# Interleaving the TensorE slot schedule and splitting the shared PSUM bank `ps_m` by columns

A Trainium2 kernel in raw Bass, reviewed for correctness before it was run.

## The reference

~~~python
import numpy as np
import jax
import jax.numpy as jnp
def _softmax(x, axis=-1):
    return jax.nn.softmax(x, axis=axis)
def _gelu(x):
    return jax.nn.gelu(x, approximate=True)
def _silu(x):
    return jax.nn.silu(x)
def _sigmoid(x):
    return jax.nn.sigmoid(x)
def _layernorm(x, axis=-1, eps=1e-05):
    m = jnp.mean(x, axis=axis, keepdims=True)
    v = jnp.var(x, axis=axis, keepdims=True)
    return (x - m) / jnp.sqrt(v + eps)
def _scatter_add(tgt, idx, src, axis=0):
    return tgt.at[idx].add(src)
def _segment_sum(src, seg, n):
    return jax.ops.segment_sum(src, seg, n)
kernel_name = 'mk_adj_preln_d1_adj_r2_7d6f76'
def setup_inputs(seed: int=0):
    np.random.seed(seed)
    _w = jnp.asarray
    def _rec_inputs():
        import jax
        import jax.numpy as jnp
        _gk = jax.random.key(seed)
        x = -0.0005963 + 1.001 * jax.random.normal(jax.random.fold_in(_gk, 1), (64, 128, 384), jnp.float32)
        _a = jax.random.bernoulli(jax.random.fold_in(_gk, 2), 0.03125, (64, 128, 128))
        adj = _a
        return (x, adj)
    x, adj = _rec_inputs()
    def _L0_gnn_setup():
        import jax, jax.numpy as jnp
        import numpy as np
        ATT_HEAD = 12
        IN_DIM = 384
        OUT_DIM = IN_DIM // ATT_HEAD
        LEAKY_ALPHA = 0.2
        B, N = (8, 256)
        key = jax.random.key(seed)
        ks = jax.random.split(key, 8)
        feat_in = jax.random.normal(ks[0], (B, N, IN_DIM), dtype=jnp.float32)
        adj = jax.random.randint(ks[1], (B, N, N), 0, 2) > 0
        lim_W = float(np.sqrt(6.0 / (IN_DIM + OUT_DIM)))
        W = jax.random.uniform(ks[2], (ATT_HEAD, IN_DIM, OUT_DIM), minval=-lim_W, maxval=lim_W, dtype=jnp.float32)
        b = jnp.zeros((OUT_DIM,), dtype=jnp.float32)
        lim_w = float(np.sqrt(6.0 / (OUT_DIM + 1)))
        w_src = jax.random.uniform(ks[3], (ATT_HEAD, OUT_DIM, 1), minval=-lim_w, maxval=lim_w, dtype=jnp.float32)
        w_dst = jax.random.uniform(ks[4], (ATT_HEAD, OUT_DIM, 1), minval=-lim_w, maxval=lim_w, dtype=jnp.float32)
        std_H = float(np.sqrt(2.0 / (IN_DIM + IN_DIM)))
        H_w = jax.random.normal(ks[5], (IN_DIM, IN_DIM), dtype=jnp.float32) * std_H
        H_b = jax.random.normal(ks[6], (IN_DIM,), dtype=jnp.float32) * 0.01
        return {'feat_in': feat_in, 'adj': adj, 'W': W, 'b': b, 'w_src': w_src, 'w_dst': w_dst, 'H_w': H_w, 'H_b': H_b}
    _L0_gnn_all = _L0_gnn_setup()
    _L0_gnn_in = {k: v for k, v in _L0_gnn_all.items() if k in ('W', 'b', 'w_src', 'w_dst', 'H_w', 'H_b')}
    del _L0_gnn_all
    return {'x': x, 'adj': adj, 'L0_gnn_W': _L0_gnn_in['W'], 'L0_gnn_b': _L0_gnn_in['b'], 'L0_gnn_w_src': _L0_gnn_in['w_src'], 'L0_gnn_w_dst': _L0_gnn_in['w_dst'], 'L0_gnn_H_w': _L0_gnn_in['H_w'], 'L0_gnn_H_b': _L0_gnn_in['H_b']}
def reference(x, adj, L0_gnn_W, L0_gnn_b, L0_gnn_w_src, L0_gnn_w_dst, L0_gnn_H_w, L0_gnn_H_b):
    import jax
    import jax.numpy as jnp
    def _L0_gnn_ref(feat_in, adj, W, b, w_src, w_dst, H_w, H_b):
        import jax, jax.numpy as jnp
        import numpy as np
        ATT_HEAD = 12
        IN_DIM = 384
        OUT_DIM = IN_DIM // ATT_HEAD
        LEAKY_ALPHA = 0.2
        B, N = (8, 256)
        h = jnp.einsum('bnd,ade->bane', feat_in, W)
        th = jnp.tanh(h)
        attn_src = jnp.einsum('bane,aeo->bano', th, w_src)
        attn_dst = jnp.einsum('bane,aeo->bano', th, w_dst)
        attn = attn_src + jnp.swapaxes(attn_dst, 2, 3)
        attn = jnp.where(attn >= 0, attn, LEAKY_ALPHA * attn)
        mask = ~adj[:, None, :, :]
        attn = jnp.where(mask, jnp.float32(-999.0), attn)
        attn = jax.nn.softmax(attn, axis=-1)
        feat_out = jnp.einsum('banm,bame->bane', attn, h) + b
        feat_out = jnp.swapaxes(feat_out, 1, 2).reshape(feat_in.shape[0], feat_in.shape[1], -1)
        feat_out = jax.nn.elu(feat_out)
        gate = jax.nn.sigmoid(feat_in @ H_w.T + H_b)
        return gate * feat_out + (1.0 - gate) * feat_in
    h = jnp.maximum(_layernorm(x, axis=-1), 0.0)
    x = x + _L0_gnn_ref(h, adj, L0_gnn_W, L0_gnn_b, L0_gnn_w_src, L0_gnn_w_dst, L0_gnn_H_w, L0_gnn_H_b)
    return x
_drawn_inputs = setup_inputs
def setup_inputs(seed=0):
    import zlib
    import numpy as np
    out = dict(_drawn_inputs(seed))
    spreads = {'L0_gnn_b': (0.0, 0.1)}
    factors = {'L0_gnn_w_src': 3.24, 'L0_gnn_H_b': 34.149}
    for name, (base, spread) in spreads.items():
        noise = np.random.default_rng([zlib.crc32(name.encode()), seed]).standard_normal(out[name].shape)
        drawn = base * np.exp(spread * noise) if base else spread * noise
        out[name] = jnp.asarray(drawn.astype(out[name].dtype))
    for name, factor in factors.items():
        out[name] = (out[name] * factor).astype(out[name].dtype)
    return out
~~~

## The kernel before

This version passed the check below.

~~~python
from contextlib import ExitStack
import concourse.bass as bass
from concourse import mybir
F32 = mybir.dt.float32
BF16 = mybir.dt.bfloat16
F16 = mybir.dt.float16
ALU = mybir.AluOpType
ACT = mybir.ActivationFunctionType
AX = mybir.AxisListType
P = 128
NB = 64
D = 384
H = 12
E = D // H
KC = D // P
DG = 4
GB = 2
RING = 8
GR = RING // GB
LAG = 3
EPS = 1e-5
LEAKY = 0.2
UG = 3
UNITS = H // UG
SLOTS = 9
NK = 4 * H
EXW = NK + 1
W_, Q_, R_, U_ = (slice(i * H, (i + 1) * H) for i in range(4))
WS = 64.0
CAP = 1e13
DEG = -200.0
def build(nc, x, adjT, W, b, w_src, w_dst, HwT, H_b, out):
    with ExitStack() as ctx:
        def sb(name, shape, dt=F32):
            return ctx.enter_context(nc.sbuf_tensor(name, shape, dt))
        def bank(name):
            return ctx.enter_context(nc.psum_tensor(name, [P, 512], F32))
        def sem(name):
            return ctx.enter_context(nc.semaphore(name))
        W_sb = sb("W_sb", [P, 2, KC, D])
        W_hi = sb("W_hi", [P, 2, KC, D], F16)
        W_lo = sb("W_lo", [P, 2, KC, D], F16)
        ident = sb("ident", [P, P])
        ident_bf = sb("ident_bf", [P, P], BF16)
        ones_bf = sb("ones_bf", [P, P], BF16)
        deg_bf = sb("deg_bf", [P, 1], BF16)
        head_rows = sb("head_rows", [P, UG])
        minus_half = sb("minus_half", [P, 1])
        minus_one = sb("minus_one", [P, 1])
        dst_cols = sb("dst_cols", [P, KC * H])
        src_cols = sb("src_cols", [P, KC * H])
        proj = sb("proj", [P, KC, NK])
        BW = NK + 2 * D
        bias_row = sb("bias_row", [1, BW])
        bias_rest = sb("bias_rest", [1, BW])
        bias_part = sb("bias_part", [1, 3, BW], BF16)
        bias_tab = sb("bias_tab", [P, BW], BF16)
        warm = sb("warm", [P, 1])
        dst_row = sb("dst_row", [1, D])
        b_row = sb("b_row", [1, E])
        D_row = sb("D_row", [1, H])
        x_in = sb("x_in", [P, RING, D])
        adj_in = sb("adj_in", [P, RING, P], adjT.dtype)
        adj_bf = sb("adj_bf", [P, RING, P], BF16)
        adj_m = sb("adj_m", [P, RING, P])
        bn6 = sb("bn6", [P, 2, 6])
        mv = sb("mv", [P, RING, 2])
        veps = sb("veps", [P, RING, 1])
        rstd = sb("rstd", [P, RING, 1])
        nbias = sb("nbias", [P, RING, 1])
        h = sb("h", [P, RING, D])
        xh = sb("xh", [P, RING, D])
        hT_hi = sb("hT_hi", [P, 2, D], F16)
        hT_lo = sb("hT_lo", [P, 2, D], F16)
        th = sb("th", [P, 2, D])
        thT = sb("thT", [P, 2, D])
        gate = sb("gate", [P, RING, D])
        ex = sb("ex", [P, RING, EXW])
        uhv = sb("uhv", [P, RING, H * (E + 1)])
        Ew = sb("Ew", [P, UNITS, UG * P])
        rden = sb("rden", [P, H])
        f1 = sb("f1", [P, 2, D])
        ef = sb("ef", [P, 2, D])
        o_sb = sb("o_sb", [P, RING, D])
        rest = sb("rest", [P, 3, GB * H])
        parts = sb("parts", [P, 3, 3, GB * H], BF16)
        ind12 = sb("ind12", [P, GB * H], BF16)
        vtab = sb("vtab", [P, GB * P], BF16)
        rtab = sb("rtab", [P, GB * P], BF16)
        vT = sb("vT", [P, 2, UG, GB * P], BF16)
        rT = sb("rT", [P, 2, GB * P], BF16)
        ps_T = bank("ps_T")
        ps_hv = [bank("ps_hv0"), bank("ps_hv1")]
        ps_g = bank("ps_g")
        ps_m = bank("ps_m")
        ps_X = [bank("ps_X0"), bank("ps_X1")]
        ps_o = bank("ps_o")
        tab_ps = ps_m[:, :].bitcast(BF16)
        pool_passed = sem("pool_passed")
        dve_passed = sem("dve_passed")
        sp_passed = sem("sp_passed")
        x_here = [sem("x_here0"), sem("x_here1")]
        adj_here = [sem("adj_here0"), sem("adj_here1")]
        weights_here = sem("weights_here")
        rows_here = sem("rows_here")
        proj_here = sem("proj_here")
        biases_here = sem("biases_here")
        zeroed = sem("zeroed")
        idents = sem("idents")
        const_step = sem("const_step")
        consts = sem("consts")
        bias_parts_step = sem("bias_parts_step")
        bias_parts = sem("bias_parts")
        bn_done = sem("bn_done")
        stats_done = sem("stats_done")
        pool_step = sem("pool_step")
        norm_ready = sem("norm_ready")
        h_ready = sem("h_ready")
        xh_ready = sem("xh_ready")
        hT_made = sem("hT_made")
        hi_ready = sem("hi_ready")
        lo_ready = sem("lo_ready")
        w_hi_ready = sem("w_hi_ready")
        w_lo_ready = sem("w_lo_ready")
        hv_made = sem("hv_made")
        th_ready = sem("th_ready")
        gate_made = sem("gate_made")
        gate_ready = sem("gate_ready")
        thT_made = sem("thT_made")
        thT_ready = sem("thT_ready")
        sd_made = sem("sd_made")
        ex_ready = sem("ex_ready")
        hvb_made = sem("hvb_made")
        uhv_ready = sem("uhv_ready")
        ucol_ready = sem("ucol_ready")
        adj_cast = sem("adj_cast")
        deg_made = sem("deg_made")
        adj_ready = sem("adj_ready")
        r_capped = sem("r_capped")
        r_ready = sem("r_ready")
        tab_step = sem("tab_step")
        tab_ready = sem("tab_ready")
        tabT_made = sem("tabT_made")
        tabT_ready = sem("tabT_ready")
        X_made = sem("X_made")
        E_ready = sem("E_ready")
        o_made = sem("o_made")
        den_ready = sem("den_ready")
        f_ready = sem("f_ready")
        ef_ready = sem("ef_ready")
        mix_step = sem("mix_step")
        o_ready = sem("o_ready")
        stored = [sem("stored0"), sem("stored1")]
        def need(eng, s, value):
            if not isinstance(value, int) or value > 0:
                eng.wait_ge(s, value)
        def settle(eng, passed):
            eng.sem_inc(passed, 1)
        def live(n):
            return not isinstance(n, int) or 0 <= n < NB
        def every_slot(eng, slot, ahead={}):
            for k in range(-2, RING):
                if k in ahead:
                    ahead[k]()
                slot(0, k)
            with eng.Fori(1, NB // RING - 1) as it:
                for k in range(RING):
                    slot(it, k)
            for k in range(RING + LAG + 1):
                slot(NB // RING - 1, k)
        x_v = x.rearrange("(q b) p d -> q p b d", b=DG)
        a_v = adjT.rearrange("(q b) j i -> q j b i", b=DG)
        o_v = out.rearrange("(q b) p d -> q p b d", b=DG)
        NQ = NB // DG
        block = ctx.enter_context(nc.Block())
        @block.sync
        def _(sp):
            def load(q, par, n):
                need(sp, xh_ready, n - RING)
                if not isinstance(q, int):
                    settle(sp, sp_passed)
                need(sp, adj_cast, (q - 1) * (DG // GB))
                if not isinstance(q, int):
                    settle(sp, sp_passed)
                g = slice(par * DG, par * DG + DG)
                sp.dma_start(x_in[:, g, :], x_v[q]).then_inc(x_here[par], 16)
                sp.dma_start(adj_in[:, g, :], a_v[q]).then_inc(adj_here[par], 16)
            def store(q, par, n):
                sp.wait_ge(o_ready, n)
                settle(sp, sp_passed)
                g = slice(par * DG, par * DG + DG)
                sp.dma_start(o_v[q], o_sb[:, g, :]).then_inc(stored[par], 16)
            load(0, 0, DG)
            for t in range(KC):
                sp.dma_start(W_sb[:, 0, t, :], W[t * P:(t + 1) * P, :]).then_inc(weights_here, 16)
                sp.dma_start(W_sb[:, 1, t, :], HwT[t * P:(t + 1) * P, :]).then_inc(weights_here, 16)
            load(1, 1, 2 * DG)
            sp.wait_ge(bias_parts, 1)
            for p in range(3):
                sp.dma_start(bias_tab[p:p + 1, :], bias_part[:, p, :]).then_inc(biases_here, 16)
            load(2, 0, 3 * DG)
            load(3, 1, 4 * DG)
            with sp.Fori(0, NQ // 2 - 2) as it:
                for par in range(2):
                    store(it * 2 + par, par, (it * 2 + par + 1) * DG)
                    load(it * 2 + par + 4, par, (it * 2 + par + 5) * DG)
            for q in range(NQ - 4, NQ):
                store(q, q % 2, (q + 1) * DG)
            for par in range(2):
                sp.wait_ge(stored[par], 16 * (NQ // 2))
        @block.gpsimd
        def _(pool):
            pool.memset(minus_half[:, :], -0.5).then_inc(const_step, 1)
            pool.memset(ident[:, :], 0.0).then_inc(const_step, 1)
            pool.wait_ge(const_step, 2)
            pool.affine_select(out=ident[:, :], in_=ident[:, :], compare_op=ALU.not_equal, fill=1.0, base=0,
                               pattern=[[-1, P]], channel_multiplier=1).then_inc(idents, 1)
            pool.wait_ge(idents, 1)
            pool.tensor_copy(ident_bf[:, :], ident[:, :]).then_inc(idents, 1)
            def slot(it, k):
                n = it * RING + k
                n1, n2 = n + 1, n + 2
                r1, r2 = (k + 1) % RING, (k + 2) % RING
                if live(n - 1):
                    rl = (k - 1) % RING
                    pool.wait_ge(ex_ready, n)
                    need(pool, o_made, (n - RING) * UNITS)
                    settle(pool, pool_passed)
                    pool.tensor_scalar(uhv[:, rl, E:H * (E + 1):E + 1], ex[:, rl, U_], WS, 0.0, ALU.mult,
                                       ALU.add).then_inc(ucol_ready, 1)
                if k % GB == 0 and live(n - GB):
                    tables(it * GR + k // GB - 1, (k // GB - 1) % GR)
                if live(n2):
                    pool.wait_ge(stats_done, n2 + 1)
                    need(pool, h_ready, n2 + 1 - RING)
                    settle(pool, pool_passed)
                    pool.tensor_scalar(veps[:, r2, :], mv[:, r2, 1:2], EPS, None, ALU.add).then_inc(pool_step, 1)
                    pool.wait_ge(pool_step, n2 * 2 + 1)
                    pool.tensor_tensor(rstd[:, r2, :], veps[:, r2, :], minus_half[:, :], ALU.pow)\
                        .then_inc(pool_step, 1)
                    pool.wait_ge(pool_step, n2 * 2 + 2)
                    settle(pool, pool_passed)
                    pool.tensor_scalar(nbias[:, r2, :], mv[:, r2, 0:1], rstd[:, r2, :], -1.0, ALU.mult,
                                       ALU.mult).then_inc(norm_ready, 1)
                if k % GB == GB - 1 and live(n1):
                    q, par = it * GR + (k + 1) // GB, (k + 1) // GB % GR
                    g = slice(par * GB, par * GB + GB)
                    pool.wait_ge(adj_here[(k + 1) // DG % 2], (it + (k + 1) // RING + 1) * 16)
                    need(pool, adj_ready, q + 1 - GR)
                    need(pool, sd_made, (q + 1 - GR) * GB)
                    settle(pool, pool_passed)
                    pool.tensor_copy(adj_bf[:, g, :], adj_in[:, g, :]).then_inc(adj_cast, 1)
                if live(n1):
                    pool.wait_ge(h_ready, n1 + 1)
                    need(pool, o_ready, n1 + 1 - RING)
                    pool.tensor_tensor(xh[:, r1, :], x_in[:, r1, :], h[:, r1, :], ALU.add).then_inc(xh_ready, 1)
            def tables(q, par):
                g = slice(par * GB, par * GB + GB)
                exg = ex[:, g, 0:3 * H].rearrange("p b (k a) -> p k b a", k=3)
                def kinds(t):
                    return t.rearrange("p k (b a) -> p k b a", b=GB)
                steps = [q * 4]
                def step(ins):
                    ins.then_inc(tab_step, 1)
                    steps[0] = steps[0] + 1
                    pool.wait_ge(tab_step, steps[0])
                    settle(pool, pool_passed)
                pool.wait_ge(r_ready, q + 1)
                need(pool, tabT_made, q)
                settle(pool, pool_passed)
                for kd in range(3):
                    last = pool.tensor_copy(kinds(parts[:, 0])[:, kd], exg[:, kd])
                step(last)
                for kd in range(3):
                    last = pool.tensor_tensor(kinds(rest)[:, kd], exg[:, kd], kinds(parts[:, 0])[:, kd],
                                              ALU.subtract)
                step(last)
                step(pool.tensor_copy(parts[:, 1], rest[:, :, :]))
                pool.tensor_copy(ind12[:, :].rearrange("p (b a) -> p b a", b=GB),
                                 ex[:, g, NK:NK + 1].broadcast_to((P, GB, H)))
                step(pool.tensor_tensor(parts[:, 2], rest[:, :, :], parts[:, 1], ALU.subtract))
                def table(t):
                    return t[:, :].rearrange("p (c s) -> p c s", s=32)[:, :, 0:UG * SLOTS]\
                        .rearrange("p c (m s) -> p c m s", m=UG)
                def one(p, kd, count):
                    return parts[:, p, kd, :].rearrange("p (c m o) -> p c m o", m=UG, o=1)\
                        .broadcast_to((P, GB * UNITS, UG, count))
                def many(kd, count):
                    return parts[:, 0:count, kd, :].rearrange("p s (c m) -> p c m s", m=UG)
                V, R = table(vtab), table(rtab)
                W, Q, Rr = range(3)
                pool.tensor_copy(V[:, :, :, 0:3], one(0, W, 3))
                pool.tensor_copy(V[:, :, :, 3:5], one(1, W, 2))
                pool.tensor_copy(V[:, :, :, 5:6], one(2, W, 1))
                pool.tensor_copy(V[:, :, :, 6:9], many(Q, 3))
                pool.tensor_copy(R[:, :, :, 0:3], many(Rr, 3))
                pool.tensor_copy(R[:, :, :, 3:5], many(Rr, 2))
                pool.tensor_copy(R[:, :, :, 5:6], one(0, Rr, 1))
                pool.tensor_copy(R[:, :, :, 6:9], ind12[:, :].rearrange("p (c m o) -> p c m o", m=UG, o=1)
                                 .broadcast_to((P, GB * UNITS, UG, 3))).then_inc(tab_ready, 1)
            every_slot(pool, slot)
        @block.scalar
        def _(act):
            def slot(it, k):
                n = it * RING + k
                n1, c = n + 1, n - LAG - 1
                r0, r1 = k % RING, (k + 1) % RING
                if live(c):
                    p = (k - LAG - 1) % 2
                    act.wait_ge(f_ready, c + 1)
                    act.activation(ef[:, p, :], f1[:, p, :], ACT.Exp, bias=minus_one[:, :]).then_inc(ef_ready, 1)
                if live(n):
                    act.wait_ge(hv_made, n + 1)
                    need(act, thT_made, n - 1)
                    act.activation(th[:, k % 2, :], ps_hv[k % 2][:, 0:D], ACT.Tanh, scale=1.0 / WS)\
                        .then_inc(th_ready, 1)
                if live(n1):
                    act.wait_ge(norm_ready, n1 + 1)
                    need(act, mix_step, (n1 - RING) * 3 + 2)
                    need(act, xh_ready, n1 + 1 - RING)
                    need(act, hT_made, n1 + 1 - RING)
                    act.activation(h[:, r1, :], x_in[:, r1, :], ACT.Relu, bias=nbias[:, r1, :],
                                   scale=rstd[:, r1, :]).then_inc(h_ready, 1)
                if live(n):
                    act.wait_ge(thT_made, n + 1)
                    need(act, sd_made, n - 1)
                    act.copy(thT[:, k % 2, :], ps_T[:, 0:D]).then_inc(thT_ready, 1)
                    act.wait_ge(gate_made, n + 1)
                    need(act, mix_step, (n - RING) * 3 + 3)
                    act.activation(gate[:, r0, :], ps_g[:, 0:D], ACT.Tanh, scale=0.5 / WS).then_inc(gate_ready, 1)
                if live(n):
                    act.wait_ge(sd_made, n + 1)
                    need(act, tab_ready, it * GR + k // GB - GR + 1)
                    need(act, ucol_ready, n + 1 - RING)
                    need(act, uhv_ready, n + 1 - RING)
                    act.activation(ex[:, r0, :], ps_m[:, 0:EXW], ACT.Exp).then_inc(ex_ready, 1)
                if live(n1):
                    act.wait_ge(hT_made, n1 + 1)
                    need(act, gate_made, n1 - 1)
                    act.copy(hT_hi[:, (k + 1) % 2, :], ps_T[:, 0:D]).then_inc(hi_ready, 1)
                if k % GB == 0 and live(n - GB):
                    q, par = it * GR + k // GB - 1, (k // GB - 1) % 2
                    act.wait_ge(tabT_made, q + 1)
                    need(act, X_made, (q - 1) * GB * UNITS)
                    for m in range(UG):
                        act.mul(vT[:, par, m, :], tab_ps[:, 0:GB * P], head_rows[:, m:m + 1])
                    act.copy(rT[:, par, :], tab_ps[:, GB * P:2 * GB * P]).then_inc(tabT_ready, 1)
            act.dma_start(dst_row[:, :], w_dst.rearrange("a e o -> o (a e)")).then_inc(rows_here, 16)
            act.dma_start(b_row[:, :], b.rearrange("(o e) -> o e", o=1)).then_inc(rows_here, 16)
            act.dma_start(bias_row[:, NK:NK + D], H_b.rearrange("(o e) -> o e", o=1)).then_inc(rows_here, 16)
            act.wait_ge(zeroed, 2)
            for m in range(4):
                for cols, w in ((dst_cols, w_dst), (src_cols, w_src)):
                    act.dma_start(cols[E * m:E * m + E, m:m + 33:16],
                                  w.rearrange("(c m) e o -> m e (c o)", m=4)[m],
                                  allow_slow_non_contiguous=True).then_inc(proj_here, 16)
            act.wait_ge(const_step, 2)
            act.activation(warm[:, :], minus_half[:, :], ACT.Exp)
            def halve():
                act.wait_ge(weights_here, 32 * KC)
                for w in range(2):
                    for c in range(KC):
                        act.mul(W_hi[:, w, c, :], W_sb[:, w, c, :], WS).then_inc(w_hi_ready, 1)
                act.wait_ge(consts, 3)
            every_slot(act, slot, {0: halve})
        @block.vector
        def _(dve):
            dve.memset(dst_cols[:, :], 0.0).then_inc(zeroed, 1)
            dve.memset(src_cols[:, :], 0.0).then_inc(zeroed, 1)
            dve.memset(bias_tab[:, :], 0.0)
            dve.memset(ones_bf[:, :], 1.0)
            dve.memset(minus_one[:, :], -1.0)
            dve.memset(vtab[:, :], 0.0)
            dve.memset(rtab[:, :], 0.0)
            dve.memset(deg_bf[:, :], DEG).then_inc(consts, 1)
            def setup():
                dve.wait_ge(idents, 2)
                iv = ident[:, :].rearrange("p (g s) -> p g s", s=32)
                for m in range(UG):
                    last = dve.tensor_reduce(head_rows[:, m:m + 1], iv[:, :, SLOTS * m:SLOTS * m + SLOTS],
                                             AX.XY, ALU.add)
                last.then_inc(consts, 1)
                dve.wait_ge(rows_here, 48)
                dve.tensor_scalar(bias_row[:, NK:NK + D], bias_row[:, NK:NK + D], WS, None, ALU.mult)
                dve.tensor_reduce(D_row[:, :], dst_row[:, :].rearrange("p (a e) -> p a e", e=E), AX.X, ALU.add,
                                  apply_absolute_value=True).then_inc(bias_parts_step, 1)
                dve.tensor_scalar(bias_row[:, NK + D:BW].rearrange("p (a e) -> p a e", e=E),
                                  b_row[:, :].rearrange("p (o e) -> p o e", o=1).broadcast_to((1, H, E)),
                                  1.0, WS, ALU.add, ALU.mult)
                dve.wait_ge(bias_parts_step, 1)
                for cols, scale in ((W_, 1.0 - LEAKY), (Q_, 1.0), (R_, LEAKY - 1.0), (U_, -1.0)):
                    last = dve.tensor_scalar(bias_row[:, cols], D_row[:, :], scale, None, ALU.mult)
                last.then_inc(bias_parts_step, 1)
                dve.wait_ge(bias_parts_step, 2)
                dve.tensor_copy(bias_part[:, 0, :], bias_row[:, :]).then_inc(bias_parts_step, 1)
                dve.wait_ge(bias_parts_step, 3)
                dve.tensor_tensor(bias_rest[:, :], bias_row[:, :], bias_part[:, 0, :], ALU.subtract)\
                    .then_inc(bias_parts_step, 1)
                dve.wait_ge(bias_parts_step, 4)
                dve.tensor_copy(bias_part[:, 1, :], bias_rest[:, :]).then_inc(bias_parts_step, 1)
                dve.wait_ge(bias_parts_step, 5)
                dve.tensor_tensor(bias_part[:, 2, :], bias_rest[:, :], bias_part[:, 1, :], ALU.subtract)\
                    .then_inc(bias_parts, 1)
                dve.wait_ge(proj_here, 128)
                dv = dst_cols[:, :].rearrange("p (c a) -> p c a", a=H)
                sv = src_cols[:, :].rearrange("p (c a) -> p c a", a=H)
                for cols, w, scale in ((W_, dv, LEAKY - 1.0), (Q_, dv, -1.0), (R_, sv, LEAKY - 1.0), (U_, dv, 1.0)):
                    last = dve.tensor_scalar(proj[:, :, cols], w, scale, None, ALU.mult)
                last.then_inc(consts, 1)
            def setup_weights():
                for w in range(2):
                    for c in range(KC):
                        dve.wait_ge(w_hi_ready, KC * w + c + 1)
                        dve.scalar_tensor_tensor(out=W_lo[:, w, c, :], in0=W_sb[:, w, c, :], scalar=WS,
                                                 in1=W_hi[:, w, c, :], op0=ALU.mult, op1=ALU.subtract)\
                            .then_inc(w_lo_ready, 1)
            def weigh(it, k, u):
                m = it * RING + k - LAG
                rm = (k - LAG) % RING
                dve.wait_ge(X_made, m * UNITS + u + 1)
                need(dve, o_made, (m - 1) * UNITS + u + 1)
                dve.scalar_tensor_tensor(
                    out=Ew[:, u, :].rearrange("p (a i) -> p a i", a=UG),
                    in0=ps_X[u % 2][:, 0:UG * P].rearrange("p (a i) -> p a i", a=UG), scalar=1.0,
                    in1=adj_m[:, rm:rm + 1, :].broadcast_to((P, UG, P)), op0=ALU.max, op1=ALU.mult)\
                    .then_inc(E_ready, 1)
            def slot(it, k):
                n = it * RING + k
                n1, n2, m, c = n + 1, n + 2, n - LAG, n - LAG - 1
                r2, rc, pc = (k + 2) % RING, (k - LAG - 1) % RING, (k - LAG - 1) % 2
                ov = ps_o[:, 0:H * (E + 1)].rearrange("p (a e) -> p a e", a=H)
                if live(c):
                    dve.wait_ge(o_made, (c + 1) * UNITS)
                    need(dve, f_ready, c)
                    dve.reciprocal(rden[:, :].rearrange("p (a o) -> p a o", o=1), ov[:, :, E:E + 1])\
                        .then_inc(den_ready, 1)
                if live(c):
                    dve.wait_ge(den_ready, c + 1)
                    need(dve, o_ready, c - 1)
                    dve.tensor_tensor(
                        f1[:, pc, :].rearrange("p (a e) -> p a e", a=H), ov[:, :, 0:E],
                        rden[:, :].rearrange("p (a o) -> p a o", o=1).broadcast_to((P, H, E)),
                        ALU.mult).then_inc(f_ready, 1)
                if k % GB == 0 and live(n - 1):
                    q, par = it * GR + k // GB - 1, (k // GB - 1) % GR
                    g = slice(par * GB, par * GB + GB)
                    dve.wait_ge(deg_made, q + 1)
                    need(dve, E_ready, (q + 1 - GR) * GB * UNITS)
                    dve.scalar_tensor_tensor(out=adj_m[:, g, :],
                                             in0=ps_m[:, 0:GB * P].rearrange("p (b i) -> p b i", b=GB),
                                             scalar=0.0, in1=adj_bf[:, g, :], op0=ALU.is_equal, op1=ALU.add)\
                        .then_inc(adj_ready, 1)
                if live(n2):
                    par = (k + 2) // DG % 2
                    dve.wait_ge(x_here[par], (it + (k + 2) // RING + 1) * 16)
                    need(dve, stats_done, n2 - 1)
                    dve.bn_stats(bn6[:, k % 2, :], x_in[:, r2, :]).then_inc(bn_done, 1)
                if live(m):
                    if (k - LAG) % GB == 0:
                        dve.wait_ge(adj_ready, it * GR + (k - LAG) // GB + 1)
                    weigh(it, k, 0)
                    weigh(it, k, 1)
                if live(n - 1):
                    rl = (k - 1) % RING
                    dve.wait_ge(hvb_made, n)
                    dve.wait_ge(ex_ready, n)
                    need(dve, o_made, (n - RING) * UNITS)
                    dve.tensor_tensor(
                        uhv[:, rl, :].rearrange("p (a e) -> p a e", a=H)[:, :, 0:E],
                        ps_hv[(k - 1) % 2][:, 0:D].rearrange("p (a e) -> p a e", a=H),
                        ex[:, rl, U_].rearrange("p (a o) -> p a o", o=1).broadcast_to((P, H, E)),
                        ALU.mult).then_inc(uhv_ready, 1)
                if live(c):
                    dve.wait_ge(ef_ready, c + 1)
                    dve.scalar_tensor_tensor(out=f1[:, pc, :], in0=ef[:, pc, :], scalar=1.0, in1=f1[:, pc, :],
                                             op0=ALU.min, op1=ALU.max).then_inc(mix_step, 1)
                if live(n2):
                    dve.wait_ge(bn_done, n2 + 1)
                    need(dve, norm_ready, n2 + 1 - RING)
                    settle(dve, dve_passed)
                    dve.bn_aggr(mv[:, r2, :], bn6[:, k % 2, :]).then_inc(stats_done, 1)
                if live(c):
                    dve.wait_ge(mix_step, c * 3 + 1)
                    dve.scalar_tensor_tensor(out=f1[:, pc, :], in0=h[:, rc, :], scalar=1.0, in1=f1[:, pc, :],
                                             op0=ALU.add, op1=ALU.subtract).then_inc(mix_step, 1)
                if live(m):
                    weigh(it, k, 2)
                if live(m):
                    weigh(it, k, 3)
                if live(c):
                    dve.wait_ge(mix_step, c * 3 + 2)
                    dve.scalar_tensor_tensor(out=f1[:, pc, :], in0=gate[:, rc, :], scalar=1.0, in1=f1[:, pc, :],
                                             op0=ALU.add, op1=ALU.mult).then_inc(mix_step, 1)
                if live(c):
                    dve.wait_ge(mix_step, c * 3 + 3)
                    need(dve, stored[(k - LAG - 1) // DG % 2], (it + (k - LAG - 1) // RING) * 16)
                    dve.scalar_tensor_tensor(out=o_sb[:, rc, :], in0=f1[:, pc, :], scalar=-0.5,
                                             in1=xh[:, rc, :], op0=ALU.mult, op1=ALU.add).then_inc(o_ready, 1)
                if k % GB == GB - 1 and live(n):
                    q, par = it * GR + k // GB, k // GB % GR
                    r = ex[:, par * GB:par * GB + GB, R_]
                    ind = ex[:, par * GB:par * GB + GB, NK:NK + 1].broadcast_to((P, GB, H))
                    dve.wait_ge(ex_ready, n + 1)
                    dve.tensor_scalar(r, r, CAP, None, ALU.min).then_inc(r_capped, 1)
                    dve.wait_ge(r_capped, q + 1)
                    dve.scalar_tensor_tensor(out=r, in0=ind, scalar=0.0, in1=r, op0=ALU.is_equal,
                                             op1=ALU.mult).then_inc(r_ready, 1)
                if live(n1):
                    p1 = (k + 1) % 2
                    dve.wait_ge(hi_ready, n1 + 1)
                    dve.tensor_tensor(hT_lo[:, p1, :], ps_T[:, 0:D], hT_hi[:, p1, :], ALU.subtract)\
                        .then_inc(lo_ready, 1)
            every_slot(dve, slot, {-1: setup, 0: setup_weights})
        @block.tensor
        def _(pe):
            def transposes(src, dst_sem):
                for c in range(KC):
                    last = pe.transpose(ps_T[:, c * P:(c + 1) * P], src[:, c * P:(c + 1) * P], ident[:, :])
                last.then_inc(dst_sem, 1)
            def outer(it, k, u):
                m = it * RING + k - LAG
                par, b4 = (k - LAG) // GB % 2, (k - LAG) % GB
                cols = slice(b4 * P, b4 * P + P)
                need(pe, E_ready, m * UNITS + u - 1)
                for a in range(UG):
                    last = pe.matmul(ps_X[u % 2][:, a * P:(a + 1) * P], vT[32 * u:32 * u + 32, par, a, cols],
                                     rT[32 * u:32 * u + 32, par, cols], start=True, stop=True)
                last.then_inc(X_made, 1)
            def attend(it, k, u):
                m = it * RING + k - LAG
                rm = (k - LAG) % RING
                pe.wait_ge(E_ready, m * UNITS + u + 1)
                for a in range(UG):
                    cols = slice((u * UG + a) * (E + 1), (u * UG + a + 1) * (E + 1))
                    last = pe.matmul(ps_o[:, cols], Ew[:, u, a * P:(a + 1) * P], uhv[:, rm, cols],
                                     start=True, stop=True)
                last.then_inc(o_made, 1)
            def high(ps, w, p0):
                for c in range(KC):
                    pe.matmul(ps, hT_hi[:, p0, c * P:(c + 1) * P], W_hi[:, w, c, :],
                              start=(c == 0 and w == 0), stop=False)
                    pe.matmul(ps, hT_hi[:, p0, c * P:(c + 1) * P], W_lo[:, w, c, :], start=False, stop=False)
            def low(ps, w, p0, made):
                for c in range(KC):
                    last = pe.matmul(ps, hT_lo[:, p0, c * P:(c + 1) * P], W_hi[:, w, c, :], start=False,
                                     stop=(c == KC - 1))
                last.then_inc(made, 1)
            def slot(it, k):
                n = it * RING + k
                n1, m = n + 1, n - LAG
                r0, r1, p0 = k % RING, (k + 1) % RING, k % 2
                if live(n):
                    pe.wait_ge(hi_ready, n + 1)
                    need(pe, uhv_ready, n - 1)
                    high(ps_hv[p0][:, 0:D], 0, p0)
                    pe.wait_ge(lo_ready, n + 1)
                    low(ps_hv[p0][:, 0:D], 0, p0, hv_made)
                if live(m):
                    if (k - LAG) % GB == 0:
                        pe.wait_ge(tabT_ready, it * GR + (k - LAG) // GB + 1)
                    outer(it, k, 0)
                    outer(it, k, 1)
                if live(n):
                    need(pe, gate_ready, n)
                    pe.matmul(ps_g[:, 0:D], ones_bf[:, :], bias_tab[:, NK:NK + D], start=True, stop=False)
                    high(ps_g[:, 0:D], 1, p0)
                if live(m):
                    pe.wait_ge(uhv_ready, m + 1)
                    pe.wait_ge(ucol_ready, m + 1)
                    need(pe, f_ready, m)
                    attend(it, k, 0)
                    outer(it, k, 2)
                    outer(it, k, 3)
                if live(n):
                    pe.wait_ge(th_ready, n + 1)
                    transposes(th[:, p0], thT_made)
                if live(m):
                    attend(it, k, 1)
                if live(n):
                    low(ps_g[:, 0:D], 1, p0, gate_made)
                    pe.wait_ge(thT_ready, n + 1)
                    need(pe, ex_ready, n)
                    need(pe, adj_ready, it * GR + (k - 2) // GB + 1)
                    need(pe, tabT_ready, it * GR + (k - 1) // GB)
                    for c in range(KC):
                        pe.matmul(ps_m[:, 0:NK], thT[:, p0, c * P:(c + 1) * P], proj[:, c, :],
                                  start=(c == 0), stop=False)
                    pe.matmul(ps_m[:, 0:NK], ones_bf[:, :], bias_tab[:, 0:NK], start=False, stop=True)
                    if k % GB == 0:
                        pe.wait_ge(adj_cast, it * GR + k // GB + 1)
                    pe.matmul(ps_m[:, NK:EXW], adj_bf[:, r0, :], deg_bf[:, :], start=True, stop=True)\
                        .then_inc(sd_made, 1)
                    pe.matmul(ps_hv[p0][:, 0:D], ones_bf[:, :], bias_tab[:, NK + D:BW], start=False, stop=True,
                              skip_group_check=True).then_inc(hvb_made, 1)
                if live(m):
                    attend(it, k, 2)
                if live(n1):
                    pe.wait_ge(h_ready, n1 + 1)
                    need(pe, thT_ready, n1)
                    transposes(h[:, r1], hT_made)
                if k % GB == 0 and live(n - GB):
                    q = it * GR + k // GB - 1
                    pe.wait_ge(tab_ready, q + 1)
                    if live(n):
                        pe.wait_ge(ex_ready, n + 1)
                    need(pe, adj_ready, q + 1)
                    for t, tab in enumerate((vtab, rtab)):
                        for b4 in range(GB):
                            last = pe.transpose(tab_ps[:, (t * GB + b4) * P:(t * GB + b4 + 1) * P],
                                                tab[:, b4 * P:(b4 + 1) * P], ident_bf[:, :])
                    last.then_inc(tabT_made, 1)
                if k % GB == 1 and live(n):
                    par = k // GB % GR
                    pe.wait_ge(ex_ready, n + 1)
                    pe.matmul(ps_m[:, 0:GB * P], ones_bf[:, :], adj_bf[:, par * GB:par * GB + GB, :]
                              .rearrange("p b i -> p (b i)"), start=True, stop=True).then_inc(deg_made, 1)
                if live(m):
                    attend(it, k, 3)
            def weights():
                pe.wait_ge(consts, 3)
                pe.wait_ge(biases_here, 48)
                pe.wait_ge(w_lo_ready, 2 * KC)
            pe.wait_ge(idents, 2)
            every_slot(pe, slot, {0: weights})
def kernel(x, adj, L0_gnn_W, L0_gnn_b, L0_gnn_w_src, L0_gnn_w_dst, L0_gnn_H_w, L0_gnn_H_b):
    import numpy as np
    import concourse.bacc as bacc
    from concourse.bass_utils import run_bass_kernel_spmd
    arrays = {
        "x": np.ascontiguousarray(x),
        "adjT": np.ascontiguousarray(np.transpose(adj, (0, 2, 1))),
        "W": np.ascontiguousarray(np.transpose(L0_gnn_W, (1, 0, 2))).reshape(D, D),
        "b": np.ascontiguousarray(L0_gnn_b),
        "w_src": np.ascontiguousarray(L0_gnn_w_src),
        "w_dst": np.ascontiguousarray(L0_gnn_w_dst),
        "HwT": np.ascontiguousarray(np.transpose(L0_gnn_H_w)),
        "H_b": np.ascontiguousarray(L0_gnn_H_b),
    }
    nc = bacc.Bacc("TRN2", target_bir_lowering=False, num_devices=1)
    args = [nc.dram_tensor(name, a.shape, mybir.dt.from_np(a.dtype), kind="ExternalInput").ap()
            for name, a in arrays.items()]
    args.append(nc.dram_tensor("out", arrays["x"].shape, F32, kind="ExternalOutput").ap())
    build(nc, *args)
    r = run_bass_kernel_spmd(nc, [arrays], core_ids=[0])
    return r.results[0]["out"]
~~~

## The change

The change keeps TensorE busy by interleaving independent work: attention matmuls are mixed with gate matmuls and `th` transposes, and `h` transposes with the projection. Degree sums and transposed tables move to columns 128 to 383 of `ps_m`, away from the projection in columns 0 to 48, so they can be issued before the projection of the same slot. ScalarE makes `hT_hi` for the next batch before the exponential, so the next slot's `hv` matmuls can start sooner. Waits that the new order makes redundant are dropped.

~~~diff
--- before.py
+++ after.py
@@ -94,9 +94,10 @@
         ps_g = bank("ps_g")
         ps_m = bank("ps_m")
         ps_X = [bank("ps_X0"), bank("ps_X1")]
         ps_o = bank("ps_o")
-        tab_ps = ps_m[:, :].bitcast(BF16)
+        deg_ps = ps_m[:, P:P + GB * P]
+        tab_ps = deg_ps.bitcast(BF16)
         pool_passed = sem("pool_passed")
         dve_passed = sem("dve_passed")
         sp_passed = sem("sp_passed")
         x_here = [sem("x_here0"), sem("x_here1")]
@@ -327,18 +328,18 @@
                     act.copy(thT[:, k % 2, :], ps_T[:, 0:D]).then_inc(thT_ready, 1)
                     act.wait_ge(gate_made, n + 1)
                     need(act, mix_step, (n - RING) * 3 + 3)
                     act.activation(gate[:, r0, :], ps_g[:, 0:D], ACT.Tanh, scale=0.5 / WS).then_inc(gate_ready, 1)
+                if live(n1):
+                    act.wait_ge(hT_made, n1 + 1)
+                    need(act, gate_made, n1 - 1)
+                    act.copy(hT_hi[:, (k + 1) % 2, :], ps_T[:, 0:D]).then_inc(hi_ready, 1)
                 if live(n):
                     act.wait_ge(sd_made, n + 1)
                     need(act, tab_ready, it * GR + k // GB - GR + 1)
                     need(act, ucol_ready, n + 1 - RING)
                     need(act, uhv_ready, n + 1 - RING)
                     act.activation(ex[:, r0, :], ps_m[:, 0:EXW], ACT.Exp).then_inc(ex_ready, 1)
-                if live(n1):
-                    act.wait_ge(hT_made, n1 + 1)
-                    need(act, gate_made, n1 - 1)
-                    act.copy(hT_hi[:, (k + 1) % 2, :], ps_T[:, 0:D]).then_inc(hi_ready, 1)
                 if k % GB == 0 and live(n - GB):
                     q, par = it * GR + k // GB - 1, (k // GB - 1) % 2
                     act.wait_ge(tabT_made, q + 1)
                     need(act, X_made, (q - 1) * GB * UNITS)
@@ -446,9 +447,9 @@
                     g = slice(par * GB, par * GB + GB)
                     dve.wait_ge(deg_made, q + 1)
                     need(dve, E_ready, (q + 1 - GR) * GB * UNITS)
                     dve.scalar_tensor_tensor(out=adj_m[:, g, :],
-                                             in0=ps_m[:, 0:GB * P].rearrange("p (b i) -> p b i", b=GB),
+                                             in0=deg_ps.rearrange("p (b i) -> p b i", b=GB),
                                              scalar=0.0, in1=adj_bf[:, g, :], op0=ALU.is_equal, op1=ALU.add)\
                         .then_inc(adj_ready, 1)
                 if live(n2):
                     par = (k + 2) // DG % 2
@@ -512,12 +513,8 @@
                         .then_inc(lo_ready, 1)
             every_slot(dve, slot, {-1: setup, 0: setup_weights})
         @block.tensor
         def _(pe):
-            def transposes(src, dst_sem):
-                for c in range(KC):
-                    last = pe.transpose(ps_T[:, c * P:(c + 1) * P], src[:, c * P:(c + 1) * P], ident[:, :])
-                last.then_inc(dst_sem, 1)
             def outer(it, k, u):
                 m = it * RING + k - LAG
                 par, b4 = (k - LAG) // GB % 2, (k - LAG) % GB
                 cols = slice(b4 * P, b4 * P + P)
@@ -525,98 +522,112 @@
                 for a in range(UG):
                     last = pe.matmul(ps_X[u % 2][:, a * P:(a + 1) * P], vT[32 * u:32 * u + 32, par, a, cols],
                                      rT[32 * u:32 * u + 32, par, cols], start=True, stop=True)
                 last.then_inc(X_made, 1)
-            def attend(it, k, u):
+            def attend(it, k, a):
                 m = it * RING + k - LAG
-                rm = (k - LAG) % RING
-                pe.wait_ge(E_ready, m * UNITS + u + 1)
-                for a in range(UG):
-                    cols = slice((u * UG + a) * (E + 1), (u * UG + a + 1) * (E + 1))
-                    last = pe.matmul(ps_o[:, cols], Ew[:, u, a * P:(a + 1) * P], uhv[:, rm, cols],
-                                     start=True, stop=True)
-                last.then_inc(o_made, 1)
-            def high(ps, w, p0):
-                for c in range(KC):
-                    pe.matmul(ps, hT_hi[:, p0, c * P:(c + 1) * P], W_hi[:, w, c, :],
-                              start=(c == 0 and w == 0), stop=False)
-                    pe.matmul(ps, hT_hi[:, p0, c * P:(c + 1) * P], W_lo[:, w, c, :], start=False, stop=False)
-            def low(ps, w, p0, made):
-                for c in range(KC):
-                    last = pe.matmul(ps, hT_lo[:, p0, c * P:(c + 1) * P], W_hi[:, w, c, :], start=False,
-                                     stop=(c == KC - 1))
-                last.then_inc(made, 1)
+                rm, u, pos = (k - LAG) % RING, a // UG, a % UG
+                cols = slice(a * (E + 1), (a + 1) * (E + 1))
+                if pos == 0:
+                    pe.wait_ge(E_ready, m * UNITS + u + 1)
+                last = pe.matmul(ps_o[:, cols], Ew[:, u, pos * P:(pos + 1) * P], uhv[:, rm, cols],
+                                 start=True, stop=True)
+                if pos == UG - 1:
+                    last.then_inc(o_made, 1)
             def slot(it, k):
                 n = it * RING + k
                 n1, m = n + 1, n - LAG
                 r0, r1, p0 = k % RING, (k + 1) % RING, k % 2
+                hi = [hT_hi[:, p0, c * P:(c + 1) * P] for c in range(KC)]
+                lo = [hT_lo[:, p0, c * P:(c + 1) * P] for c in range(KC)]
+                hv, g = ps_hv[p0][:, 0:D], ps_g[:, 0:D]
                 if live(n):
                     pe.wait_ge(hi_ready, n + 1)
                     need(pe, uhv_ready, n - 1)
-                    high(ps_hv[p0][:, 0:D], 0, p0)
-                    pe.wait_ge(lo_ready, n + 1)
-                    low(ps_hv[p0][:, 0:D], 0, p0, hv_made)
+                    for c in range(KC):
+                        pe.matmul(hv, hi[c], W_hi[:, 0, c, :], start=(c == 0), stop=False)
+                        pe.matmul(hv, hi[c], W_lo[:, 0, c, :], start=False, stop=False)
                 if live(m):
                     if (k - LAG) % GB == 0:
                         pe.wait_ge(tabT_ready, it * GR + (k - LAG) // GB + 1)
                     outer(it, k, 0)
                     outer(it, k, 1)
                 if live(n):
+                    pe.wait_ge(lo_ready, n + 1)
+                    for c in range(KC):
+                        last = pe.matmul(hv, lo[c], W_hi[:, 0, c, :], start=False, stop=(c == KC - 1))
+                    last.then_inc(hv_made, 1)
+                if live(n):
                     need(pe, gate_ready, n)
-                    pe.matmul(ps_g[:, 0:D], ones_bf[:, :], bias_tab[:, NK:NK + D], start=True, stop=False)
-                    high(ps_g[:, 0:D], 1, p0)
+                    pe.matmul(g, ones_bf[:, :], bias_tab[:, NK:NK + D], start=True, stop=False)
                 if live(m):
                     pe.wait_ge(uhv_ready, m + 1)
                     pe.wait_ge(ucol_ready, m + 1)
                     need(pe, f_ready, m)
-                    attend(it, k, 0)
+                for c in range(KC):
+                    if live(n):
+                        pe.matmul(g, hi[c], W_hi[:, 1, c, :], start=False, stop=False)
+                    if live(m):
+                        attend(it, k, 2 * c)
+                    if live(n):
+                        pe.matmul(g, hi[c], W_lo[:, 1, c, :], start=False, stop=False)
+                    if live(m):
+                        attend(it, k, 2 * c + 1)
+                if live(m):
                     outer(it, k, 2)
                     outer(it, k, 3)
                 if live(n):
                     pe.wait_ge(th_ready, n + 1)
-                    transposes(th[:, p0], thT_made)
-                if live(m):
-                    attend(it, k, 1)
-                if live(n):
-                    low(ps_g[:, 0:D], 1, p0, gate_made)
-                    pe.wait_ge(thT_ready, n + 1)
-                    need(pe, ex_ready, n)
-                    need(pe, adj_ready, it * GR + (k - 2) // GB + 1)
-                    need(pe, tabT_ready, it * GR + (k - 1) // GB)
-                    for c in range(KC):
-                        pe.matmul(ps_m[:, 0:NK], thT[:, p0, c * P:(c + 1) * P], proj[:, c, :],
-                                  start=(c == 0), stop=False)
-                    pe.matmul(ps_m[:, 0:NK], ones_bf[:, :], bias_tab[:, 0:NK], start=False, stop=True)
-                    if k % GB == 0:
-                        pe.wait_ge(adj_cast, it * GR + k // GB + 1)
-                    pe.matmul(ps_m[:, NK:EXW], adj_bf[:, r0, :], deg_bf[:, :], start=True, stop=True)\
-                        .then_inc(sd_made, 1)
-                    pe.matmul(ps_hv[p0][:, 0:D], ones_bf[:, :], bias_tab[:, NK + D:BW], start=False, stop=True,
-                              skip_group_check=True).then_inc(hvb_made, 1)
-                if live(m):
-                    attend(it, k, 2)
-                if live(n1):
-                    pe.wait_ge(h_ready, n1 + 1)
-                    need(pe, thT_ready, n1)
-                    transposes(h[:, r1], hT_made)
+                for c in range(KC):
+                    if live(n):
+                        last = pe.transpose(ps_T[:, c * P:(c + 1) * P], th[:, p0, c * P:(c + 1) * P], ident[:, :])
+                        if c == KC - 1:
+                            last.then_inc(thT_made, 1)
+                    if live(m):
+                        attend(it, k, 2 * UG + c)
+                for c in range(KC):
+                    if live(n):
+                        last = pe.matmul(g, lo[c], W_hi[:, 1, c, :], start=False, stop=(c == KC - 1))
+                        if c == KC - 1:
+                            last.then_inc(gate_made, 1)
+                    if live(m):
+                        attend(it, k, 3 * UG + c)
                 if k % GB == 0 and live(n - GB):
                     q = it * GR + k // GB - 1
                     pe.wait_ge(tab_ready, q + 1)
-                    if live(n):
-                        pe.wait_ge(ex_ready, n + 1)
                     need(pe, adj_ready, q + 1)
                     for t, tab in enumerate((vtab, rtab)):
                         for b4 in range(GB):
                             last = pe.transpose(tab_ps[:, (t * GB + b4) * P:(t * GB + b4 + 1) * P],
                                                 tab[:, b4 * P:(b4 + 1) * P], ident_bf[:, :])
                     last.then_inc(tabT_made, 1)
                 if k % GB == 1 and live(n):
                     par = k // GB % GR
-                    pe.wait_ge(ex_ready, n + 1)
-                    pe.matmul(ps_m[:, 0:GB * P], ones_bf[:, :], adj_bf[:, par * GB:par * GB + GB, :]
+                    pe.wait_ge(adj_cast, it * GR + k // GB + 1)
+                    need(pe, tabT_ready, it * GR + k // GB)
+                    pe.matmul(deg_ps, ones_bf[:, :], adj_bf[:, par * GB:par * GB + GB, :]
                               .rearrange("p b i -> p (b i)"), start=True, stop=True).then_inc(deg_made, 1)
-                if live(m):
-                    attend(it, k, 3)
+                if live(n):
+                    pe.wait_ge(thT_ready, n + 1)
+                    need(pe, ex_ready, n)
+                if live(n1):
+                    pe.wait_ge(h_ready, n1 + 1)
+                for c in range(KC):
+                    if live(n1):
+                        last = pe.transpose(ps_T[:, c * P:(c + 1) * P], h[:, r1, c * P:(c + 1) * P], ident[:, :])
+                        if c == KC - 1:
+                            last.then_inc(hT_made, 1)
+                    if live(n):
+                        pe.matmul(ps_m[:, 0:NK], thT[:, p0, c * P:(c + 1) * P], proj[:, c, :],
+                                  start=(c == 0), stop=False)
+                if live(n):
+                    pe.matmul(ps_m[:, 0:NK], ones_bf[:, :], bias_tab[:, 0:NK], start=False, stop=True)
+                    if k % GB == 0:
+                        pe.wait_ge(adj_cast, it * GR + k // GB + 1)
+                    pe.matmul(ps_m[:, NK:EXW], adj_bf[:, r0, :], deg_bf[:, :], start=True, stop=True)\
+                        .then_inc(sd_made, 1)
+                    pe.matmul(hv, ones_bf[:, :], bias_tab[:, NK + D:BW], start=False, stop=True,
+                              skip_group_check=True).then_inc(hvb_made, 1)
             def weights():
                 pe.wait_ge(consts, 3)
                 pe.wait_ge(biases_here, 48)
                 pe.wait_ge(w_lo_ready, 2 * KC)
~~~

## The check

The check is the build for the chip, then a run in the instruction-level simulator with its race detector on. The run must end, and the outputs must be finite and agree with the reference within bounds. The ways it can end:

A. it passes
B. a data race: two accesses to the same memory (SBUF, PSUM or DRAM) that nothing orders, a PSUM bank conflict among them
C. a semaphore race: a wait that different increments can meet, or an increment or clear that is not ordered with a wait and can change what the wait sees
D. deadlock or hang: instructions wait on each other for ever, whether the build finds the cycle, the simulator stops, or the run times out
E. NaN or inf turns up in an output or on the way
F. wrong values: finite, but they differ from the reference by more than the check allows
G. a read of memory that was never written or still holds another tile's data, or an access out of bounds
H. the build refuses the kernel: no space, an operand or instruction that the hardware rules do not allow, or a check of the builder such as low-precision accumulation
I. the chip stops the program with an error

## The review, before the run

**Bank `ps_m` (highest risk).** Tables and degree sums now use columns disjoint from the projection's, but all three still share one bank. The Trainium skill's PSUM page says two engines in one bank and quadrant collide even on different columns. Every cross-engine pair therefore needs an order, and several explicit waits were removed.

- Table transposes, even n, q = n/2-1. They must follow the exp of n-1. `pe.wait_ge(tab_ready, q + 1)` follows `r_ready` q+1, which DVE raises only after `ex_ready` 2q+2 = n. At n = 64, where no `th_ready` wait exists, this chain still holds. `need(pe, adj_ready, q + 1)` covers DVE's degree read.
- Degree matmul, odd n = 2q+1. `need(pe, tabT_ready, it * GR + k // GB)` is q, so ScalarE's table read from slot n-1 is done. The exp of n-1 is no longer named here, and `hi_ready` no longer implies it. However, PE has already passed `pe.wait_ge(th_ready, n + 1)`, and ScalarE issues tanh n after exp n-1. At n = 1, `tabT_ready` needs 0 and emits no wait, so `th_ready` 2 alone gives the order, and it suffices.
- Projection n. `need(pe, ex_ready, n)` covers the previous exp. For even n, ScalarE's table read comes after exp n, which waits on `sd_made` n+1. PE's next `ps_m` write is the degree matmul, behind `tabT_ready`.
- Projection n, odd. DVE reads `deg_ps` in slot n+1, after its own `dve.wait_ge(ex_ready, n + 1)` at the end of slot n. Projection n and exp n are both over by then. The next PE write is the table transpose, behind `adj_ready`.

**Written bits.** The projection's first matmul clears bits over the whole bank while tables or degrees await reading. The same skill page says bits are cleared, not data. The old kernel already relied on this: the `ps_m[:, NK:EXW]` matmul starts afresh before the exp reads the projection. No other write enters `ps_m` between the projection's start and its bias stop. The interleaved `h` transposes go to `ps_T`, and the long gate group has `ps_g` to itself.

**`ps_T`.** The `th` transposes follow `hi_ready` n+1 and `lo_ready` n+1, so both readers of the old `h` image are done. The `h` transposes follow `thT_ready` n+1. In slot -1 there is no earlier occupant.

**`ps_X`, `Ew`, `ps_o`.** Heads 0–5, 6–8 and 9–11 are each issued once. `o_made` rises four times per batch, at `pos == UG - 1`, and `E_ready` is awaited at each `pos == 0`. `f_ready` m protects `ps_o`; the `outer` waits are unchanged.

**`hT_hi`, `hT_lo`, `ps_hv`.** The early `hT_hi` copy waits for `gate_made` n, after the last use of that parity. The bias matmul into `ps_hv` follows `th_ready`.

**Deadlock.** Within a slot, PE makes `hv_made`, `thT_made`, `gate_made`, `hT_made`, `sd_made`. ScalarE consumes them in that order. Moving the copy ahead of exp matches the `h` transposes finishing before `sd_made`. `tab_ready` needs Pool in slot n, which needs DVE and ScalarE from slot n-1 and PE from earlier slots. `adj_cast` q+1 comes from Pool slot 2q-1. Weigh 2 and 3 need `outer` 2 and 3, issued before the attention heads that wait on them. Drain slots 64 to 67 use only m and c work, plus, in slot 64, the n = 64 tables and the `live(n - 1)` work of batch 63.

**Shapes and numerics.** `deg_ps` has 256 fp32 columns, so its BF16 view has the 512 needed, aligned and inside one bank. Accumulation order in `ps_g` and `ps_hv` is unchanged. Bitcasting a sliced access pattern is new, but writers and readers share the view.

The place deserving least trust is the degree matmul's implicit order behind exp n-1 through `th_ready`. It relies on in-order completion on ScalarE, which the kernel also relies on for its four-instruction `tabT_ready` group.

A 0.88, B 0.05, C 0.01, D 0.02, E 0.005, F 0.015, G 0.005, H 0.01, I 0.005

Forecast: A

## The result

The version passed the check.

## Which parts matter

Each of these was run through the same check:

- the change without its part at lines 516 to 547 (from `def transposes(src, dst_sem):`) of the kernel before: was refused by the build ("IndexError: index 4 for dimension 1 is out of range [0, 4) for [128, 4, 384]. Note bass does not support negative indexing. /   line 648, in _: every_slot(pe, slot, {0: weights}) /   line 166, in every_slot: slot(0, k)")

## Why

The passing run settles that the whole change is ordered and numerically right under this check. It does not say which wait carries which pair. The following is traced from the code.

**Two writers share columns 128 to 383 of `ps_m`.** Table transposes write them in even slots, and the degree matmul writes them in odd slots.

- A degree matmul must not overwrite tables that ScalarE still reads. In odd slot n, `need(pe, tabT_ready, it * GR + k // GB)` asks for (n-1)/2. That is the count ScalarE reaches after its table reads in slot n-1.
- A table transpose must not overwrite degrees that VectorE still reads. `need(pe, adj_ready, q + 1)` orders this.
- Batch 2 shows how much the second wait carries. There m = -1, so PE has made no `E_ready` wait yet. `lo_ready` 3 and `tab_ready` 1 trace back only to VectorE's slot 1, while the degree read stands in VectorE's slot 2. Without `adj_ready` 1, nothing would order PE's write against that read, which would be a race on the same columns (not run).

**The exponential reads columns 0 to 48 of the same bank.** The old direct waits on `ex_ready` n+1 before the tables and the degrees are gone.

- For tables, the order is now the chain from `ex_ready` n through VectorE's `r_ready` to Pool's `tab_ready` q+1.
- For degrees, ScalarE raises `th_ready` n+1 after the exp of n-1 in its own program order. From n = 3 on, `tabT_ready` is also raised after that exp. At n = 1 the `tabT_ready` value is 0 and emits no wait, so `th_ready` 2 stands alone.
- For the next projection, `need(pe, ex_ready, n)` remains.

**The projection no longer waits on tables or degrees directly.** Before an even projection from slot 2 on, PE has passed `adj_ready` at the table transposes, and the previous table read was covered by `tabT_ready` at the degree matmul one slot earlier. Before an odd projection from slot 3 on, PE has passed `tabT_ready` in the same slot. Slots 0 and 1 have no earlier table or degree read to wait for. VectorE reads degrees in slot n+1 only after its own `dve.wait_ge(ex_ready, n + 1)`, so projection n is finished.

**Columns had to be split.** The table transposes now precede projection n, but ScalarE reads the tables after exp n. With the old base at column 0, the projection would overwrite the first table columns before they were copied (not run). `ps_m[:, P:P + GB * P]` keeps them apart.

**ScalarE and PE agree on the order.** PE emits the last `h` transpose, with `hT_made`, before `sd_made`. ScalarE copies `hT_hi` first and runs the exponential second. The copy's `need(act, gate_made, n1 - 1)` covers the old image of that parity, as ScalarE's `act.wait_ge(gate_made, n + 1)` earlier in the slot already does.

**Attention is now indexed by head.** The calls `2 * c`, `2 * c + 1`, `2 * UG + c` and `3 * UG + c` cover heads 0 to 11 once each. The new `attend` splits a head into `u` and `pos`, waits at `pos == 0` and increments at `pos == UG - 1`, so `o_made` still rises four times per batch.

The run with the old helpers left in place was refused with "index 4 for dimension 1 is out of range [0, 4) for [128, 4, 384]". That is the shape of `Ew`: the old `attend` took head 4 for a unit. This run ties the helper to its callers and says nothing about synchronisation. No run removed a single wait, and none isolated the column split or the ScalarE reorder.

## On a chip

The Trainium skill's PSUM page says engines touching one bank and quadrant at once collide even at different columns, so the chip depends on every cross-engine pair in `ps_m` being apart in time, including the n = 1 pair that rests on ScalarE's own order through `th_ready`. No chip run is shown, and nothing shown says whether the new schedule is faster.

## The review in hindsight

The forecast was right. The deciding step was treating the shared bank as one resource in spite of the column split, then rebuilding each removed `ex_ready` wait from what remained: `r_ready` to `tab_ready` for the tables, `th_ready` for the degrees. It also tested the edges, n = 1, where a wait vanishes, and n = 64, where `th_ready` is absent.

One point was less exact than the code allows. The review says the exp of n-1 "is no longer named here" and rests its least-trust verdict on `th_ready`. ScalarE raises `tabT_ready` after the exp of the same slot, so from n = 3 on the degree matmul's `need(pe, tabT_ready, it * GR + k // GB)` covers that exp too. Only n = 1 leans on `th_ready` alone.

The review names `adj_ready` as the cover for VectorE's degree read but does not say where it stands alone. At batch 2 it is the sole order between PE's write and VectorE's read of the same columns.

## What to carry to other kernels

When a reorder removes waits on a shared PSUM bank, list every pair of accesses by different engines on that bank and find the wait or chain that still orders each pair, even where the columns differ. Repeat the list for the first trips and the drain, where a wait value of 0 or a dead stage removes links. When a helper's index changes meaning, for example from a unit to a head, change the helper and all its callers together: the mixed version here was refused by the build.
